# A change to a kernel

A Trainium2 kernel in raw Bass. Each change is traced through the code before it is run; then its result is given, and at the end why.

## The inputs

From the reference program:

~~~python
kernel_name = 'mk_adaln_ffn_d1_seqx_r8_919c57'
~~~

The reference program's inputs, by name, type and shape:

~~~text
x: float32 [16, 128, 128]
fside_Bx1x1024x16_0: float32 [16, 1, 128, 16]
cond_1024: float32 [16, 128]
L0_cond_W: float32 [128, 128]
L0_cond_fc_bias: float32 [128]
L0_ffn_gate_w: float32 [16, 128]
L0_ffn_up_w: float32 [16, 512, 128]
L0_ffn_up_b: float32 [16, 512]
L0_ffn_gw: float32 [16, 512, 128]
L0_ffn_gb: float32 [16, 512]
L0_ffn_down_w: float32 [16, 128, 512]
L0_ffn_down_b: float32 [16, 128]
L0_ffn_sh_gate_w: float32 [256, 128]
L0_ffn_sh_up_w: float32 [256, 128]
L0_ffn_sh_down_w: float32 [128, 256]
~~~

## The kernel

This version passes the check below.

~~~python
from contextlib import ExitStack
import concourse.bass as bass
from concourse import mybir
ALU = mybir.AluOpType
ACT = mybir.ActivationFunctionType
AX_X = mybir.AxisListType.X
F32 = mybir.dt.float32
BF16 = mybir.dt.bfloat16
I32 = mybir.dt.int32
F32R = mybir.dt.float32r
F16 = mybir.dt.float16
I16 = mybir.dt.int16
P = 128
B = 16
T = B * P
R = 16
E = 16
CAP = T * 2 // E
CT = CAP // P
F = 512
FC = F // P
SH = 256
SC = SH // P
K = P // E
CH = T // K
HB = CH // P
ROW = P + E
UPPER = [4.0 ** (6 - n) for n in range(7)]
LOWER = [4.0 ** (7 - n) for n in range(8)]
STEPS = len(UPPER) + len(LOWER)
C_WT, C_COND, C_FCB = 0, 128, 144
C_FIRST = C_FCB + 1
C_GATE, C_ID, C_J, C_UNIT = C_FIRST, C_FIRST + 240, C_FIRST + 368, C_FIRST + 370
C_NEXT = C_UNIT + 3 * STEPS
C_N = C_NEXT + 3 * STEPS
WARM = 9
IN_STEPS = [0, 1, 2, 3, 4, 6, 7, 8, 9, 10, 11, 12, 13]
OUT_STEPS = [2, 3, 4, 5, 7, 8, 9, 10, 11, 12, 13, 14]
ROWS_STEPS = [1, 1, 2, 3, 4, 5, 10, 11]
ROWS_ORDER = [2, 1, 0, 3]
UPPER_STEPS, LOWER_STEPS = [6, 7], [8, 9, 10, 11]
GATE_AT = P - E
B_ONES, B_HALF, B_LOW, B_IOTA = 0, P, 2 * P, 3 * P
B_BLK = B_IOTA + P * B
B_NEG = B_BLK + E * B
B_N = B_NEG + E * B
V = 16
GROUPS = [(0, 1), (1, 1), (2, 2), (4, 2), (6, 4), (10, 4), (14, 2)]
GROUP_IN = {1: 3, 3: 4, 5: 5, 7: 6}
AHEAD = 4
ROWS_N, Y_N, OWN = 8, 4, 13
S_G, S_U, S_D = 0, SH, 2 * SH
S_N = 3 * SH
G_G, G_U, G_GB, G_UB = 0, F, 2 * F, 2 * F + FC
G_N = 2 * F + 2 * FC
def moe_program(nc, xT, fsT, cf, cb, shw, wgu, wd, down_b, out):
    ctx = ExitStack()
    with ctx:
        def sb(name, shape, dt=F32):
            return ctx.enter_context(nc.sbuf_tensor(name, shape, dt))
        def sem(name):
            return ctx.enter_context(nc.semaphore(name))
        table = nc.dram_tensor("h_and_scores", (T, ROW), F32, kind="Internal").ap()
        xT_sb = sb("xT_sb", [P, B, P])
        fs_sb = sb("fs_sb", [P, 4, P])
        cf_sb = sb("cf_sb", [P, C_N])
        cb_sb = sb("cb_sb", [P, B_IOTA + V * E + E * B], BF16)
        db_sb = sb("db_sb", [P, E, P])
        wgu_own = [sb(f"wgu{i}", [P, G_N]) for i in range(OWN)]
        wd_own = [sb(f"wd{i}", [P, FC, P]) for i in range(OWN)]
        biasT = sb("biasT", [P, B])
        weff = sb("weff", [P, B, P])
        hT = sb("hT", [P, T])
        hrow = sb("hrow", [P, B, ROW])
        score = sb("score", [P, CH])
        cand = sb("cand", [P, 3])
        place = sb("place", [P, 1])
        coarse_at = sb("coarse_at", [P, 1])
        place4 = sb("place4", [P, 1])
        passed = sb("passed", [P, 3])
        cnt = sb("cnt", [P, 4], BF16)
        warm = sb("warm", [P, P], BF16)
        spare = sb("spare", [P, 2])
        rank_cnt = sb("rank_cnt", [P, 3], BF16)
        ident16 = sb("ident16", [P, P], F16)
        thr = sb("thr", [P, 1])
        digits_of = sb("digits_of", [P, 2 * B, E], I16)
        digit = sb("digit", [P, V, E], I16)
        digit1 = sb("digit1", [P, V, 1], I16)
        number = sb("number", [P, B, E], F16)
        spread_at = {n: sb(f"spread_at{n}", [V * n, n, V // 2], F16) for n in (1, 2, 4)}
        tile_at = {n: sb(f"tile_at{n}", [V * n, CT], F16) for n in (1, 2, 4)}
        digit_is = [sb(f"digit_is{i}", [P, 2 * B * V * 4], F16) for i in range(2)]
        numbered = [sb(f"numbered{i}", [P, B * V * 4], F16) for i in range(2)]
        spread = sb("spread", [V * 4, 4, V // 2, V], F16)
        idx = sb("idx", [P, E, CT], I32)
        sh_silu = [sb(f"sh_silu{i}", [P, SH]) for i in range(2)]
        sh_act = [sb(f"sh_act{i}", [P, SH]) for i in range(2)]
        first = sb("first", [P, B, P])
        rows_all = sb("rows_all", [P, ROWS_N, CT, ROW])
        rows = [rows_all[:, i] for i in range(ROWS_N)]
        sh_sb = rows_all[:, 4:ROWS_N].rearrange("p i c o -> p (i c o)")[:, 0:S_N]
        weight = [sb(f"weight{i}", [P, CT]) for i in range(4)]
        x_hi = [sb(f"x_hi{i}", [P, CAP], F32R) for i in range(2)]
        x_lo = [sb(f"x_lo{i}", [P, CAP], F32R) for i in range(2)]
        w_hi = [sb(f"w_hi{i}", [P, 2 * F], F32R) for i in range(2)]
        w_lo = [sb(f"w_lo{i}", [P, 2 * F], F32R) for i in range(2)]
        silu = sb("silu", [P, FC, CAP])
        act_sb = [sb(f"act{i}", [P, FC, CAP]) for i in range(2)]
        y_raw = sb("y_raw", [P, CT, P])
        y_sb = [t[:].rearrange("p (c o) -> p c o", c=CT) for t in sh_silu + sh_act]
        words = [t[:].rearrange("p f c -> p (f c)") for t in (act_sb[0], act_sb[1], silu)]
        def scratch(buffer, at, n, dt=F32):
            size = n * (4 if dt == F32 else 2) // 4
            part = words[buffer][:, at:at + size]
            return part if dt == F32 else part.bitcast(dt)
        above, equal, zeros = [scratch(0, n * CH, CH) for n in range(3)]
        hits = scratch(0, 3 * CH, 2 * CH, BF16).rearrange("p (j c) -> p j c", j=2)
        ranks = scratch(1, 0, 2 * CH).rearrange("p (j c) -> p j c", j=2)
        signs = scratch(1, 2 * CH, CH)
        fine = scratch(1, 3 * CH, CH, mybir.dt.uint16)
        higher = scratch(1, 3 * CH + CH // 2, CH, BF16)
        slot = scratch(2, 0, CH, F16)
        place_of = scratch(2, CH // 2, CH, I16)
        flat = [t[:].rearrange("p b c -> p (b c)") for t in (weff, hrow)] + [hT[:]] + [
            t[:].rearrange("p b c -> p (b c)") for t in (xT_sb,)]
        wgu_sb = [t[:] for t in wgu_own] + [t[:, 0:G_N] for t in flat]
        wd_sb = [t[:] for t in wd_own] + [t[:, G_N:G_N + F].rearrange("p (f o) -> p f o", o=P) for t in flat]
        low_banks = ctx.enter_context(nc.psum_tensor("low_banks", [P, 4, 512], F32))
        high_banks = ctx.enter_context(nc.psum_tensor("high_banks", [P, 4, 512], F32))
        down_banks = low_banks[:, 1:3, :]
        bank = [low_banks[:, i, :] for i in range(4)] + [high_banks[:, i, :] for i in range(4)]
        WT = cf_sb[:, C_WT:C_WT + P]
        ident = cf_sb[:, C_ID:C_ID + P]
        token = cf_sb[:, C_J:C_J + 1]
        ones = cb_sb[:, B_ONES:B_ONES + P]
        half = cb_sb[:, B_HALF:B_HALF + P]
        thr16 = thr[:].bitcast(mybir.dt.uint16)
        halves = score[:].bitcast(mybir.dt.uint16).rearrange("p (c two) -> p c two", two=2)
        lower = cb_sb[:, B_LOW:B_LOW + P]
        from_one = cb_sb[:, B_IOTA:B_IOTA + V * E].rearrange("p (v e) -> p v e", e=E)
        block_at = cb_sb[:, B_IOTA + V * E:].rearrange("p (e b) -> p b e", b=B)
        ld_fs = [sem(f"ld_fs{n}") for n in range(4)]
        ld_wt, ld_cf, ld_cb, warm_ready = (
            sem("ld_wt"), sem("ld_cf"), sem("ld_cb"), sem("warm_ready"))
        ld_x = [sem(f"ld_x{g}") for g in range(4)]
        ld_sh, ld_db = sem("ld_sh"), sem("ld_db")
        ld_wgu = [sem(f"ld_wgu{i}") for i in range(E)]
        ld_wd = [sem(f"ld_wd{i}") for i in range(E)]
        bias_ready, lowrank_ready, weff_ready = sem("bias_ready"), sem("lowrank_ready"), sem("weff_ready")
        y_ready, h_ready, hrow_T = sem("y_ready"), sem("h_ready"), sem("hrow_T")
        hrow_ready = sem("hrow_ready")
        logits_ready, score_ready, scoreT, hscore_ready = (
            sem("logits_ready"), sem("score_ready"), sem("scoreT"), sem("hscore_ready"))
        counted, counted_act, summed, cand_ready, fine_ready, higher_ready = (
            sem("counted"), sem("counted_act"), sem("summed"), sem("cand_ready"), sem("fine_ready"),
            sem("higher_ready"))
        sh_gu, sh_silu_ready, sh_act_ready, sh_down, first_ready = (
            sem("sh_gu"), sem("sh_silu_ready"), sem("sh_act_ready"), sem("sh_down"), sem("first_ready"))
        rank_counted, offs_ready, slot_ready, slotT, chain = (
            sem("rank_counted"), sem("offs_ready"), sem("slot_ready"), sem("slotT"), sem("chain"))
        table_done = [sem(f"table_done{i}") for i in range(2)]
        first_done = [sem(f"first_done{i}") for i in range(2)]
        tables_ready, numbered_ready, grid_ready = sem("tables_ready"), sem("numbered_ready"), sem("grid_ready")
        spread_ready, idx_summed, idx_ready = sem("spread_ready"), sem("idx_summed"), sem("idx_ready")
        gathered = [sem(f"gathered{i}") for i in range(ROWS_N)]
        scattered = [sem(f"scattered{i}") for i in range(Y_N)]
        xin_T, x_hi_ready, x_lo_ready = sem("xin_T"), sem("x_hi_ready"), sem("x_lo_ready")
        w_hi_ready, w_lo_ready, w_lo_first = sem("w_hi_ready"), sem("w_lo_ready"), sem("w_lo_first")
        gu_ready, silu_ready, act_ready = sem("gu_ready"), sem("silu_ready"), sem("act_ready")
        down_ready, y_read, y_done = sem("down_ready"), sem("y_read"), sem("y_done")
        def landed(e, slots, each=16):
            return (e // slots + 1) * each
        def by_block(t, size):
            return t[:, 0:B * V * size].rearrange("p (b v e) -> p b v e", b=B, e=size)
        def by_digit(t, size):
            return t[:, 0:2 * B * V * size].rearrange("p (d v e) -> p d v e", d=2 * B, e=size)
        def group_of(e):
            return [n for n, (at, size) in enumerate(GROUPS) if at <= e < at + size][0]
        def index_bank(n):
            return bank[5] if n == 1 else bank[0]
        def low_at(g):
            return 4 if g else 0
        sh_bank = [bank[1], bank[7]]
        rows_bank = [bank[5], bank[6], bank[2], bank[3]]
        def shared_behind(n, finish, start):
            if n in IN_STEPS:
                start(IN_STEPS.index(n))
            if n in OUT_STEPS:
                finish(OUT_STEPS.index(n))
        def load_fs(queue, n):
            queue.dma_start(fs_sb[32 * n:32 * n + R, :, :], fsT.rearrange("r (g n) o -> r g n o", n=4)[:, :, n, :]
                            ).then_inc(ld_fs[n], 16)
        block = ctx.enter_context(nc.Block())
        @block.sync
        def _(sp):
            for n in range(2):
                load_fs(sp, n)
            for g in range(4):
                sp.dma_start(xT_sb[:, 4 * g:4 * g + 4, :], xT[:, 4 * g:4 * g + 4, :]).then_inc(ld_x[g], 16)
                if g == 1:
                    sp.dma_start(cf_sb[:, C_FIRST:], cf[:, C_FIRST:]).then_inc(ld_cf, 16)
            sp.dma_start(cb_sb[:, 0:B_IOTA + V * E], cb[:, 0:B_IOTA + V * E]).then_inc(ld_cb, 16)
            sp.dma_start(cb_sb[:, B_IOTA + V * E:], cb[:, B_BLK:B_BLK + E * B]).then_inc(ld_cb, 16)
            sp.dma_start(sh_sb[:], shw).then_inc(ld_sh, 16)
            def load_weights(e):
                sp.dma_start(wgu_sb[e], wgu[e]).then_inc(ld_wgu[e], 16)
                sp.dma_start(wd_sb[e], wd[e]).then_inc(ld_wd[e], 16)
            for e in range(2):
                load_weights(e)
            sp.dma_start(db_sb[:], down_b.partition_broadcast(P)).then_inc(ld_db, 16)
            for e in range(2, OWN):
                load_weights(e)
            sp.wait_ge(y_ready, B)
            load_weights(OWN)
            sp.wait_ge(hrow_ready, 4)
            sp.wait_ge(hscore_ready, 1)
            trows = table.rearrange("(b p) c -> p b c", p=P)
            for n in range(2):
                sp.dma_start(trows[:, 8 * n:8 * n + 8, :], hrow[:, 8 * n:8 * n + 8, :]).then_inc(table_done[n], 16)
            for n in range(2):
                sp.wait_ge(table_done[n], 16)
            load_weights(OWN + 1)
            orows = out.rearrange("b p c -> p b c")
            for n in range(2):
                sp.wait_ge(first_ready, 8 * (n + 1))
                sp.dma_start(orows[:, 8 * n:8 * n + 8, :], first[:, 8 * n:8 * n + 8, :]).then_inc(first_done[n], 16)
            sp.wait_ge(x_hi_ready, 2)
            for e in range(OWN + 2, E):
                load_weights(e)
            for e in range(E - Y_N, E):
                sp.wait_ge(scattered[e % Y_N], landed(e, Y_N, 16 * CT))
        @block.tensor
        def _(pe):
            def keep_warm(n, to=bank[7]):
                for _ in range(n):
                    pe.matmul(to, nc.const_aps.tensor(1.0, [P, P], BF16),
                              nc.const_aps.tensor(1.0, [P, to.shape[1]], BF16), start=True, stop=True)
            keep_warm(WARM)
            def low_rank(g):
                if g > 1:
                    pe.wait_ge(weff_ready, g)
                for n in range(4):
                    f = fs_sb[32 * n:32 * n + R, g, :]
                    mm = pe.matmul(bank[low_at(g) + n][:, g * P:(g + 1) * P], f, f, start=True, stop=True)
                mm.then_inc(lowrank_ready, 1)
            def project(g):
                pe.wait_ge(weff_ready, g + 1)
                pe.wait_ge(ld_x[g], 16)
                for b in range(4 * g, 4 * g + 4):
                    if g:
                        pe.wait_ge(h_ready, b - 3)
                    pe.matmul(bank[b % 4][:, g * P:(g + 1) * P], weff[:, b, :], xT_sb[:, b, :],
                              start=True, stop=True).then_inc(y_ready, 1)
            def logits(h):
                for j in range(K // 2):
                    k = 2 * j + h
                    pe.wait_ge(h_ready, HB * (k + 1))
                    at = C_GATE + GATE_AT - E * k + 2 * E * j
                    mm = pe.matmul(bank[4][2 * E * j:2 * E * (j + 1), 0:CH], cf_sb[:, at:at + 2 * E],
                                   hT[:, k * CH:(k + 1) * CH], start=(h == 0), stop=(h == 1))
                if h == 1:
                    mm.then_inc(logits_ready, 1)
            def h_rows(g):
                for b in range(4 * g, 4 * g + 4):
                    tr = pe.transpose(rows_bank[g][:, b % 4 * P:(b % 4 + 1) * P], hT[:, b * P:(b + 1) * P], ident)
                tr.then_inc(hrow_T, 1)
            for n in range(4):
                pe.wait_ge(ld_fs[n], 16)
            low_rank(0)
            low_rank(1)
            pe.wait_ge(weff_ready, 1)
            keep_warm(9, bank[3][:, 2 * P:])
            project(0)
            low_rank(2)
            project(1)
            low_rank(3)
            project(2)
            project(3)
            pe.wait_ge(ld_cf, 16)
            logits(0)
            logits(1)
            h_rows(ROWS_ORDER[0])
            def shared_in(t):
                if t > 1:
                    pe.wait_ge(sh_act_ready, t - 1)
                for c in range(2 * SC):
                    mm = pe.matmul(sh_bank[t % 2][:, c * P:(c + 1) * P], sh_sb[:, c * P:(c + 1) * P],
                                   hT[:, t * P:(t + 1) * P], start=True, stop=True)
                mm.then_inc(sh_gu, 1)
            def shared_out(t, chunks=range(SC)):
                if 0 in chunks:
                    if t:
                        pe.wait_ge(first_ready, t)
                    else:
                        pe.wait_ge(hrow_ready, 1)
                    pe.matmul(bank[2][:, 0:P], xT_sb[:, t, :], ident, start=True, stop=False)
                    pe.wait_ge(sh_act_ready, t + 1)
                for c in chunks:
                    mm = pe.matmul(bank[2][:, 0:P], sh_act[t % 2][:, c * P:(c + 1) * P],
                                   sh_sb[:, S_D + c * P:S_D + (c + 1) * P], start=False, stop=(c == SC - 1))
                if SC - 1 in chunks:
                    mm.then_inc(sh_down, 1)
            def sum_counts(n):
                pe.wait_ge(counted, n + 1)
                if n >= len(UPPER):
                    pe.wait_ge(higher_ready, 1)
                    pe.matmul(bank[0][:, 0:3], ones, cnt[:, 3:4].broadcast_to([P, 3]), start=True, stop=False)
                pe.matmul(bank[0][:, 0:2], ones, cnt[:, 0:2], start=n < len(UPPER), stop=n < len(UPPER))
                pe.wait_ge(counted_act, n + 1)
                pe.matmul(bank[0][:, 2:3], half, cnt[:, 2:3], start=n < len(UPPER), stop=True).then_inc(summed, 1)
            pe.wait_ge(ld_cb, 32)
            pe.wait_ge(ld_sh, 16)
            pe.wait_ge(score_ready, 1)
            for h in range(HB):
                tr = pe.transpose(bank[4][:, h * P:(h + 1) * P], score[:, h * P:(h + 1) * P], ident)
            tr.then_inc(scoreT, 1)
            h_rows(ROWS_ORDER[1])
            for n in range(STEPS):
                sum_counts(n)
                if n < 2:
                    h_rows(ROWS_ORDER[n + 2])
                if n - 1 in OUT_STEPS:
                    shared_out(OUT_STEPS.index(n - 1), [SC - 1])
                shared_behind(n, lambda t: shared_out(t, range(SC - 1)), shared_in)
            shared_out(len(OUT_STEPS) - 1, [SC - 1])
            shared_in(13)
            pe.wait_ge(rank_counted, 1)
            pe.matmul(bank[0][:, 8:10], lower, rank_cnt[:, 1:3], start=True, stop=False)
            pe.matmul(bank[0][:, 8:10], ones, rank_cnt[:, 0:2], start=False, stop=True).then_inc(offs_ready, 1)
            shared_out(12)
            pe.wait_ge(hrow_ready, 4)
            pe.wait_ge(slot_ready, 1)
            for h in range(HB):
                mm = pe.matmul(bank[3][:, h * P:(h + 1) * P], slot[:, h * P:(h + 1) * P], ident16[:],
                               start=True, stop=True)
            mm.then_inc(slotT, 1)
            shared_in(14)
            shared_out(13)
            def grid(n):
                pe.wait_ge(numbered_ready, n + 1)
                if n > 1:
                    pe.wait_ge(idx_ready, n if n > 2 else 1)
                size = GROUPS[n][1]
                for b in range(B):
                    at = slice(b * V * size, (b + 1) * V * size)
                    mm = pe.matmul(index_bank(n)[0:V * size, 0:V * size], digit_is[n % 2][:, at], numbered[n % 2][:, at],
                                   start=(b == 0), stop=(b == B - 1))
                mm.then_inc(grid_ready, 1)
            def columns(n):
                size = GROUPS[n][1]
                pe.wait_ge(spread_ready, n + 1)
                for e in range(size):
                    mm = pe.matmul(index_bank(n)[:, 256 + CT * e:256 + CT * (e + 1)],
                                   spread[0:V * size, e].rearrange("k h v -> k (h v)"), tile_at[size][:],
                                   start=True, stop=True)
                mm.then_inc(idx_summed, 1)
            def transpose_rows(e):
                pe.wait_ge(gathered[e % ROWS_N], landed(e, ROWS_N, 16 * CT))
                if e:
                    pe.wait_ge(x_lo_ready, e)
                for c in range(CT):
                    tr = pe.transpose(bank[3][:, c * P:(c + 1) * P], rows[e % ROWS_N][:, c, 0:P], ident)
                tr.then_inc(xin_T, 1)
            def gate_up(e, behind=()):
                p = e % 2
                pe.wait_ge(x_lo_ready, e + 1)
                if e:
                    pe.wait_ge(w_lo_ready, e * 2)
                else:
                    pe.wait_ge(w_lo_first, 2)
                for f in range(FC):
                    if e:
                        pe.wait_ge(act_ready, (e - 1) * FC + (f + 1))
                    for n in range(2):
                        w = slice(n * F + f * P, n * F + (f + 1) * P)
                        to = bank[4 + f][:, n * CAP:(n + 1) * CAP]
                        pe.matmul(to, w_hi[p][:, w], x_hi[p][:], start=True, stop=False)
                        pe.matmul(to, w_hi[p][:, w], x_lo[p][:], start=False, stop=False)
                        mm = pe.matmul(to, w_lo[p][:, w], x_hi[p][:], start=False, stop=True)
                    mm.then_inc(gu_ready, 1)
                    if behind and f == behind[0]:
                        behind[1](behind[2])
            def down(e, chunks=range(FC)):
                pe.wait_ge(ld_wd[e], 16)
                if e:
                    pe.wait_ge(y_read, e)
                for f in chunks:
                    pe.wait_ge(act_ready, e * FC + (f + 1))
                    for c in range(CT):
                        mm = pe.matmul(down_banks[:, c, 0:P], act_sb[e % 2][:, f, c * P:(c + 1) * P],
                                       wd_sb[e][:, f, :], start=(f == 0), stop=(f == FC - 1))
                        if e == E - 1 and f == FC - 1:
                            mm.then_inc(down_ready, 1)
                if e < E - 1 and FC - 1 in chunks:
                    mm.then_inc(down_ready, 1)
            pe.wait_ge(tables_ready, 1)
            grid(0)
            columns(0)
            shared_in(15)
            grid(1)
            shared_out(14, [0])
            columns(1)
            shared_out(14, [1])
            keep_warm(2, bank[6])
            shared_out(15)
            keep_warm(2, bank[6])
            transpose_rows(0)
            grid(2)
            pe.wait_ge(first_ready, B)
            gate_up(0, (0, columns, 2))
            down(0, range(0, 2))
            transpose_rows(1)
            down(0, range(2, FC))
            for e in range(1, E):
                gate_up(e)
                if e in GROUP_IN:
                    grid(GROUP_IN[e])
                if e + 1 < E:
                    transpose_rows(e + 1)
                down(e)
                if e in GROUP_IN:
                    columns(GROUP_IN[e])
        @block.scalar
        def _(act):
            act.dma_start(cf_sb[:, 0:C_FIRST], cf[:, 0:C_FIRST]).then_inc(ld_wt, 16)
            for n in range(2, 4):
                load_fs(act, n)
            act.wait_ge(warm_ready, 1)
            act.activation(spare[:, 0:1], warm[:, 0:1], ACT.Gelu)
            act.wait_ge(bias_ready, 1)
            for b in range(B):
                act.wait_ge(y_ready, b + 1)
                act.activation(hT[:, b * P:(b + 1) * P], bank[b % 4][:, b // 4 * P:(b // 4 + 1) * P],
                               ACT.Gelu, bias=biasT[:, b:b + 1]).then_inc(h_ready, 1)
            def upper_weights(e, n):
                if n == 0:
                    act.wait_ge(ld_wgu[e], 16)
                    if e >= 2:
                        act.wait_ge(gu_ready, (e - 1) * FC)
                act.activation(w_hi[e % 2][:, n * F:(n + 1) * F], wgu_sb[e][:, n * F:(n + 1) * F], ACT.Copy
                               ).then_inc(w_hi_ready, 1)
            act.wait_ge(logits_ready, 1)
            act.activation(score[:], bank[4][:, 0:CH], ACT.Sigmoid).then_inc(score_ready, 1)
            act.wait_ge(score_ready, 1)
            def count_third(n):
                act.wait_ge(cand_ready, n + 1)
                if n:
                    act.wait_ge(summed, n)
                if n == len(UPPER):
                    act.wait_ge(fine_ready, 1)
                with nc.allow_low_precision(reason="integers up to 256"):
                    data = halves[:, :, 1] if n < len(UPPER) else fine[:]
                    act.activation(signs[:], data, ACT.Sign,
                                   bias=cand[:, 2:3], accum_out=cnt[:, 2:3]).then_inc(counted_act, 1)
            def shared_read(t):
                act.wait_ge(sh_gu, t + 1)
                if t > 1:
                    act.wait_ge(sh_act_ready, t - 1)
                act.activation(sh_silu[t % 2][:], sh_bank[t % 2][:, 0:SH], ACT.Silu).then_inc(sh_silu_ready, 1)
            def shared_y(t):
                act.wait_ge(sh_down, t + 1)
                act.activation(first[:, t, :], bank[2][:, 0:P], ACT.Copy).then_inc(first_ready, 1)
            def copy_rows(g, blocks):
                act.wait_ge(hrow_T, 1 + ROWS_ORDER.index(g))
                return act.activation(hrow[:, 4 * g + blocks.start:4 * g + blocks.stop, 0:P],
                                      rows_bank[g][:, blocks.start * P:blocks.stop * P].rearrange(
                                          "p (b o) -> p b o", o=P), ACT.Copy)
            count_third(0)
            act.activation(spare[:, 1:2], warm[:, 0:1], ACT.Silu)
            for n in range(1, STEPS):
                count_third(n)
                shared_behind(n - 1, shared_y, shared_read)
                for m in range(len(ROWS_STEPS)):
                    if ROWS_STEPS[m] == n:
                        part = copy_rows(ROWS_ORDER[m // 2], slice(m % 2 * 2, m % 2 * 2 + 2))
                        if m % 2:
                            part.then_inc(hrow_ready, 1)
                if n in UPPER_STEPS:
                    upper_weights(0, UPPER_STEPS.index(n))
                if n == 1:
                    act.wait_ge(scoreT, 1)
                    act.activation(hrow[:, :, P:ROW].rearrange("p (k h) e -> p h k e", h=HB),
                                   bank[4][:, 0:CH].rearrange("p (h k e) -> p h k e", h=HB, k=K), ACT.Copy
                                   ).then_inc(hscore_ready, 1)
            shared_behind(STEPS - 1, shared_y, shared_read)
            for n in range(2):
                upper_weights(1, n)
            shared_read(13)
            shared_y(12)
            shared_read(14)
            shared_y(13)
            shared_read(15)
            shared_y(14)
            shared_y(15)
            def read_rows(e):
                act.wait_ge(gathered[e % ROWS_N], landed(e, ROWS_N, 16 * CT))
                act.activation(weight[e % 4][:], rows[e % ROWS_N][:, :, P + e], ACT.Copy)
                act.wait_ge(xin_T, e + 1)
                if e >= 2:
                    act.wait_ge(gu_ready, (e - 1) * FC)
                act.activation(x_hi[e % 2][:], bank[3][:, 0:CAP], ACT.Copy).then_inc(x_hi_ready, 1)
            def silus(e):
                for f in range(FC):
                    act.wait_ge(gu_ready, e * FC + (f + 1))
                    if e:
                        act.wait_ge(act_ready, (e - 1) * FC + (f + 1))
                    act.activation(silu[:, f, :], bank[4 + f][:, 0:CAP], ACT.Silu,
                                   bias=wgu_sb[e][:, G_GB + f:G_GB + f + 1]).then_inc(silu_ready, 1)
            def scaled(e):
                if e >= Y_N:
                    act.wait_ge(scattered[e % Y_N], landed(e - Y_N, Y_N, 16 * CT))
                for c in range(CT):
                    if e < E - 1:
                        if c == 0:
                            act.wait_ge(y_read, e + 1)
                    else:
                        act.wait_ge(y_read, e + 1 + c)
                    y = act.activation(y_sb[e % Y_N][:, c, :], y_raw[:, c, :], ACT.Copy,
                                       scale=weight[e % 4][:, c:c + 1])
                    if c == CT - 1 or e == E - 1:
                        y.then_inc(y_done, 1)
            read_rows(0)
            for e in range(E):
                silus(e)
                if e == 0:
                    upper_weights(e + 2, 0)
                if e + 1 < E:
                    read_rows(e + 1)
                if 0 < e < E - 2:
                    upper_weights(e + 2, 0)
                if e + 2 < E:
                    upper_weights(e + 2, 1)
                scaled(e)
        @block.gpsimd
        def _(pool):
            def gather(e, c):
                if c == 0:
                    pool.wait_ge(idx_ready, group_of(e) + 1)
                    if e >= ROWS_N:
                        pool.wait_ge(x_hi_ready, e - ROWS_N + 1)
                pool.indirect_dma_start(rows[e % ROWS_N][:, c, :], None, table,
                                        bass.IndirectOffsetOnAxis(ap=idx[:, e, c:c + 1], axis=0)
                                        ).then_inc(gathered[e % ROWS_N], 16)
            def scatter(e):
                if e:
                    pool.wait_ge(scattered[(e - 1) % Y_N], landed(e - 1, Y_N, 16 * CT))
                for c in range(CT):
                    if c == 0 or e == E - 1:
                        pool.wait_ge(y_done, e + 1 + c)
                    pool.indirect_dma_start(out.rearrange("b p c -> (b p) c"),
                                            bass.IndirectOffsetOnAxis(ap=idx[:, e, c:c + 1], axis=0),
                                            y_sb[e % Y_N][:, c, :], None, compute_op=ALU.add
                                            ).then_inc(scattered[e % Y_N], 16)
            for m, n in enumerate(LOWER_STEPS):
                w = slice(m * CAP, (m + 1) * CAP)
                pool.wait_ge(w_hi_ready, m // 2 + 1)
                pool.wait_ge(cand_ready, n + 1)
                part = pool.tensor_tensor(w_lo[0][:, w], wgu_sb[0][:, w], w_hi[0][:, w], ALU.subtract)
                if m % 2:
                    part.then_inc(w_lo_first, 1)
            for n in range(2):
                pool.wait_ge(table_done[n], 16)
            tiles = [(e, c) for e in range(E) for c in range(CT)]
            for e, c in tiles[:CT * AHEAD]:
                gather(e, c)
            for n in range(2):
                pool.wait_ge(first_done[n], 16)
            at = CT * AHEAD
            for e in range(E):
                scatter(e)
                ahead = 2
                for g, c in tiles[at:at + ahead]:
                    gather(g, c)
                at += ahead
        @block.vector
        def _(dve):
            linked = [0]
            def link(ins):
                linked[0] += 1
                ins.then_inc(chain, 1)
                dve.wait_ge(chain, linked[0])
            dve.memset(warm[:], 0.0).then_inc(warm_ready, 1)
            dve.memset(zeros[:], 0.0)
            dve.memset(rank_cnt[:], 0.0)
            dve.wait_ge(ld_wt, 16)
            dve.tensor_scalar(biasT[:], cf_sb[:, C_COND:C_COND + B], cf_sb[:, C_FCB:C_FCB + 1], None, ALU.add
                              ).then_inc(bias_ready, 1)
            for g in range(4):
                dve.wait_ge(lowrank_ready, g + 1)
                dve.scalar_tensor_tensor(weff[:, 4 * g:4 * g + 4, :],
                                         (high_banks if low_at(g) else low_banks)[:, :, g * P:(g + 1) * P],
                                         1.0 / (P * R),
                                         WT[:, None, :].broadcast_to([P, 4, P]), ALU.mult, ALU.add
                                         ).then_inc(weff_ready, 1)
            dve.wait_ge(ld_cf, 16)
            link(dve.tensor_copy(cand[:], cf_sb[:, C_NEXT:C_NEXT + 3]))
            dve.engine_nop().then_inc(cand_ready, 1)
            dve.wait_ge(ld_cb, 32)
            dve.tensor_scalar(number[:], block_at, token, None, ALU.add)
            dve.tensor_scalar(digit[:], from_one, -1.0, None, ALU.add)
            dve.tensor_scalar(digit1[:], from_one[:, :, 0:1], -1.0, None, ALU.add)
            for size in (1, 2, 4):
                half = V // 2 * size
                with nc.allow_low_precision(reason="zeros and ones"):
                    dve.tensor_reduce(tile_at[size][:], ident[0:V * size, 0:V * size].rearrange(
                        "k (c q) -> k c q", c=CT), AX_X, ALU.add)
                last = dve.tensor_tensor(spread_at[size][:],
                                         ident[0:V * size, 0:half].rearrange("k (h e) -> k e h", e=size),
                                         ident[0:V * size, half:2 * half].rearrange("k (h e) -> k e h", e=size),
                                         ALU.add)
            last.then_inc(tables_ready, 1)
            dve.tensor_copy(ident16[:], ident)
            def shared_mul(t):
                dve.wait_ge(sh_silu_ready, t + 1)
                if t > 1:
                    dve.wait_ge(sh_down, t - 1)
                dve.tensor_tensor(sh_act[t % 2][:], sh_silu[t % 2][:], sh_bank[t % 2][:, SH:2 * SH], ALU.mult
                                  ).then_inc(sh_act_ready, 1)
            def lower_weights(e, n):
                dve.wait_ge(w_hi_ready, e * 2 + (n + 1))
                dve.tensor_tensor(w_lo[e % 2][:, n * F:(n + 1) * F], wgu_sb[e][:, n * F:(n + 1) * F],
                                  w_hi[e % 2][:, n * F:(n + 1) * F], ALU.subtract).then_inc(w_lo_ready, 1)
            dve.wait_ge(score_ready, 1)
            for n in range(STEPS):
                upper = n < len(UPPER)
                data = halves[:, :, 1] if upper else fine[:]
                first_step = n in (0, len(UPPER))
                last_step = n in (len(UPPER) - 1, STEPS - 1)
                if n == len(UPPER):
                    dve.tensor_scalar(higher[:], halves[:, :, 1], coarse_at[:], None, ALU.is_gt, ALU.add,
                                      accum_out=cnt[:, 3:4]).then_inc(higher_ready, 1)
                for j in range(2):
                    c = dve.tensor_scalar(hits[:, j, :], data, cand[:, j:j + 1], -CH / 2, ALU.is_ge, ALU.add,
                                          accum_out=cnt[:, j:j + 1])
                c.then_inc(counted, 1)
                if not first_step:
                    link(dve.tensor_scalar(place4[:], place[:], 4.0, None, ALU.mult))
                if n - 2 in IN_STEPS:
                    shared_mul(IN_STEPS.index(n - 2))
                dve.wait_ge(summed, n + 1)
                link(dve.tensor_scalar(passed[:], bank[0][:, 0:3], float(CAP - T // 2),
                                       0.0 if first_step else place4[:], ALU.is_ge, ALU.add,
                                       accum_out=place[:]))
                if not last_step:
                    unit = C_UNIT + 3 * n
                    nxt = C_NEXT + 3 * (n + 1)
                    dve.scalar_tensor_tensor(cand[:], cf_sb[:, unit:unit + 3], place[:],
                                             cf_sb[:, nxt:nxt + 3], ALU.mult, ALU.add).then_inc(cand_ready, 1)
                    dve.wait_ge(cand_ready, n + 2)
                elif upper:
                    dve.scalar_tensor_tensor(fine[:], halves[:, :, 1], place[:], halves[:, :, 0], ALU.is_equal,
                                             ALU.mult).then_inc(fine_ready, 1)
                    dve.tensor_copy(coarse_at[:], place[:])
                    dve.tensor_copy(thr16[:, 1:2], place[:])
                    nxt = C_NEXT + 3 * (n + 1)
                    dve.tensor_copy(cand[:], cf_sb[:, nxt:nxt + 3]).then_inc(cand_ready, 1)
                    dve.wait_ge(cand_ready, n + 2)
            link(dve.tensor_copy(thr16[:, 0:1], place[:]))
            dve.tensor_scalar(above[:], score[:], thr[:], None, ALU.is_gt)
            link(dve.tensor_scalar(equal[:], score[:], thr[:], None, ALU.is_equal))
            dve.tensor_tensor_scan(ranks[:, 0, :], above[:], zeros[:], 0.0, ALU.add, ALU.add)
            link(dve.tensor_tensor_scan(ranks[:, 1, :], equal[:], zeros[:], 0.0, ALU.add, ALU.add))
            dve.tensor_copy(rank_cnt[:, 1:3], ranks[:, :, CH - 1]).then_inc(rank_counted, 1)
            shared_mul(B - 4)
            dve.wait_ge(offs_ready, 1)
            dve.scalar_tensor_tensor(above[:], ranks[:, 0, :], bank[0][:, 8:9], above[:], ALU.add, ALU.mult)
            link(dve.scalar_tensor_tensor(equal[:], ranks[:, 1, :], bank[0][:, 9:10], equal[:], ALU.add, ALU.mult))
            dve.tensor_tensor(slot[:], above[:], equal[:], ALU.add).then_inc(slot_ready, 1)
            shared_mul(13)
            dve.wait_ge(slotT, 1)
            link(dve.tensor_scalar(place_of[:], bank[3][:, 0:CH], -1.0, None, ALU.add))
            dve.tensor_scalar(digits_of[:, 0:B].rearrange("p b e -> p (b e)"), place_of[:], 4, None,
                              ALU.logical_shift_right)
            link(dve.tensor_scalar(digits_of[:, B:2 * B].rearrange("p b e -> p (b e)"), place_of[:], V - 1, None,
                                   ALU.bitwise_and))
            def digit_hots(n):
                at, size = GROUPS[n]
                shape = [P, 2 * B, V, size]
                if n > 1:
                    dve.wait_ge(grid_ready, n - 1)
                link(dve.tensor_tensor(by_digit(digit_is[n % 2], size),
                                       digits_of[:, :, None, at:at + size].broadcast_to(shape),
                                       (digit1 if size == 1 else digit)[:, None, :, 0:size].broadcast_to(shape),
                                       ALU.is_equal))
            def number_hots(n):
                at, size = GROUPS[n]
                dve.tensor_tensor(by_block(numbered[n % 2], size), by_digit(digit_is[n % 2], size)[:, B:2 * B],
                                  number[:, :, None, at:at + size].broadcast_to([P, B, V, size]), ALU.mult
                                  ).then_inc(numbered_ready, 1)
            def spread_grid(n):
                size = GROUPS[n][1]
                shape = [V * size, size, V // 2, V]
                dve.wait_ge(grid_ready, n + 1)
                if n:
                    dve.wait_ge(idx_summed, n)
                dve.tensor_tensor(spread[0:V * size, 0:size],
                                  index_bank(n)[0:V * size, 0:V * size].rearrange("k (v e) -> k e v", e=size)[
                                      :, :, None, :].broadcast_to(shape),
                                  spread_at[size][:, :, :, None].broadcast_to(shape), ALU.mult
                                  ).then_inc(spread_ready, 1)
            def indices(n):
                at, size = GROUPS[n]
                dve.wait_ge(idx_summed, n + 1)
                dve.tensor_copy(idx[:, at:at + size, :], index_bank(n)[:, 256:256 + CT * size].rearrange(
                    "p (e c) -> p e c", c=CT)).then_inc(idx_ready, 1)
            def gated(e, chunks=range(FC)):
                for f in chunks:
                    dve.wait_ge(silu_ready, e * FC + (f + 1))
                    if e >= 2 and f == 0:
                        dve.wait_ge(down_ready, e - 1)
                    dve.scalar_tensor_tensor(act_sb[e % 2][:, f, :], bank[4 + f][:, CAP:2 * CAP],
                                             wgu_sb[e][:, G_UB + f:G_UB + f + 1], silu[:, f, :],
                                             ALU.add, ALU.mult).then_inc(act_ready, 1)
            def lower_rows(e):
                dve.wait_ge(x_hi_ready, e + 1)
                dve.tensor_tensor(x_lo[e % 2][:], bank[3][:, 0:CAP], x_hi[e % 2][:], ALU.subtract
                                  ).then_inc(x_lo_ready, 1)
            def biased(e):
                if e:
                    dve.wait_ge(y_done, e)
                if e < E - 1:
                    dve.wait_ge(down_ready, e + 1)
                    dve.tensor_tensor(y_raw[:], down_banks[:, :, 0:P],
                                      db_sb[:, e:e + 1, :].broadcast_to([P, CT, P]), ALU.add).then_inc(y_read, 1)
                    return
                for c in range(CT):
                    dve.wait_ge(down_ready, e + 1 + c)
                    dve.tensor_tensor(y_raw[:, c, :], down_banks[:, c, 0:P], db_sb[:, e, :], ALU.add
                                      ).then_inc(y_read, 1)
            digit_hots(0)
            number_hots(0)
            shared_mul(14)
            spread_grid(0)
            indices(0)
            digit_hots(1)
            number_hots(1)
            spread_grid(1)
            indices(1)
            shared_mul(15)
            digit_hots(2)
            number_hots(2)
            for n in range(2):
                lower_weights(1, n)
            dve.wait_ge(ld_db, 16)
            lower_rows(0)
            spread_grid(2)
            indices(2)
            for e in range(E):
                gated(e)
                if e == 1:
                    lower_weights(2, 0)
                if e + 1 < E:
                    lower_rows(e + 1)
                if e == 1:
                    lower_weights(2, 1)
                if e in GROUP_IN:
                    spread_grid(GROUP_IN[e])
                if 0 < e < E - 2:
                    lower_weights(e + 2, 0)
                biased(e)
                if e in GROUP_IN:
                    indices(GROUP_IN[e])
                if 0 < e < E - 2:
                    lower_weights(e + 2, 1)
                if e + 1 in GROUP_IN:
                    digit_hots(GROUP_IN[e + 1])
                    number_hots(GROUP_IN[e + 1])
def kernel(x, fside_Bx1x1024x16_0, cond_1024, L0_cond_W, L0_cond_fc_bias, L0_ffn_gate_w, L0_ffn_up_w, L0_ffn_up_b,
           L0_ffn_gw, L0_ffn_gb, L0_ffn_down_w, L0_ffn_down_b, L0_ffn_sh_gate_w, L0_ffn_sh_up_w, L0_ffn_sh_down_w):
    import ml_dtypes
    import numpy as np
    import concourse.bacc as bacc
    from concourse.bass_utils import run_bass_kernel_spmd
    f32 = np.float32
    p = np.arange(P)
    cf = np.zeros((P, C_N), f32)
    cf[:, C_WT:C_WT + P] = np.transpose(L0_cond_W)
    cf[:, C_COND:C_COND + B] = np.transpose(cond_1024)
    cf[:, C_FCB] = L0_cond_fc_bias
    cf[:, C_GATE + GATE_AT:C_GATE + GATE_AT + E] = np.transpose(L0_ffn_gate_w)
    cf[:, C_ID:C_ID + P] = np.eye(P)
    cf[:, C_J] = p
    cf[:, C_J + 1] = -p
    for n in range(STEPS):
        unit = (UPPER + LOWER)[n]
        cf[:, C_UNIT + 3 * n:C_UNIT + 3 * n + 3] = unit, unit, -unit
        cf[:, C_NEXT + 3 * n:C_NEXT + 3 * n + 3] = unit, 2 * unit, 0.5 - 3 * unit
    cb = np.zeros((P, B_N), f32)
    same = p[:, None] % E == p[None, :] % E
    cb[:, B_ONES:B_ONES + P] = same
    cb[:, B_HALF:B_HALF + P] = 0.5 * same
    cb[:, B_LOW:B_LOW + P] = same & (p[:, None] // E < p[None, :] // E)
    cb[:, B_IOTA:B_IOTA + P * B] = np.repeat(p + 1, B)
    cb[:, B_BLK:B_BLK + E * B] = np.tile((P * np.arange(B)).reshape(K, HB).T.ravel(), E)
    cb[:, B_NEG:B_NEG + E * B] = -cb[:, B_BLK:B_BLK + E * B]
    cb = cb.astype(ml_dtypes.bfloat16)
    def down_layout(w):
        h = w.shape[-1]
        v = np.swapaxes(np.asarray(w), -1, -2)
        v = v.reshape(v.shape[:-2] + (h // P, P, P))
        return np.ascontiguousarray(np.moveaxis(v, -3, -2))
    def bias_layout(v):
        return np.moveaxis(np.asarray(v).reshape(E, FC, P), 1, 2)
    arrays = {
        "xT": np.ascontiguousarray(np.transpose(x, (2, 0, 1))),
        "fsT": np.ascontiguousarray(np.transpose(np.asarray(fside_Bx1x1024x16_0)[:, 0], (2, 0, 1))),
        "cf": cf,
        "cb": cb,
        "shw": np.concatenate([np.transpose(L0_ffn_sh_gate_w), np.transpose(L0_ffn_sh_up_w),
                               down_layout(L0_ffn_sh_down_w).reshape(P, SH)], axis=1),
        "wgu": np.concatenate([np.swapaxes(np.asarray(L0_ffn_gw), 1, 2), np.swapaxes(np.asarray(L0_ffn_up_w), 1, 2),
                               bias_layout(L0_ffn_gb), bias_layout(L0_ffn_up_b)], axis=2),
        "wd": down_layout(L0_ffn_down_w),
        "down_b": np.ascontiguousarray(L0_ffn_down_b),
    }
    nc = bacc.Bacc("TRN2", target_bir_lowering=False, num_devices=1)
    args = [nc.dram_tensor(f"in_{n}", a.shape, mybir.dt.from_np(a.dtype), kind="ExternalInput").ap()
            for n, a in arrays.items()]
    out = nc.dram_tensor("out_0", (B, P, P), F32, kind="ExternalOutput").ap()
    moe_program(nc, *args, out)
    r = run_bass_kernel_spmd(nc, [{f"in_{n}": a for n, a in arrays.items()}], core_ids=[0])
    return r.results[0]["out_0"]
~~~

## The check

Each version is built for the chip and then run in the instruction-level simulator with its race detector on. The run must end, and the outputs must be finite and agree with the reference within bounds. A version can fail by a data race, a semaphore race, a deadlock, NaN or inf, wrong values, a read of memory that it has not written, or a refusal by the build. The simulator fills memory that was never written with NaN and refuses most reads of bytes that still belong to an earlier tile.

## Change 1, to the kernel above

~~~diff
--- before.py
+++ after.py
@@ -143,6 +143,7 @@
         ld_fs = [sem(f"ld_fs{n}") for n in range(4)]
         ld_wt, ld_cf, ld_cb, warm_ready = (
             sem("ld_wt"), sem("ld_cf"), sem("ld_cb"), sem("warm_ready"))
+        grids_ready = sem("grids_ready")
         ld_x = [sem(f"ld_x{g}") for g in range(4)]
         ld_sh, ld_db = sem("ld_sh"), sem("ld_db")
         ld_wgu = [sem(f"ld_wgu{i}") for i in range(E)]
@@ -330,6 +331,7 @@
             pe.matmul(bank[0][:, 8:10], ones, rank_cnt[:, 0:2], start=False, stop=True).then_inc(offs_ready, 1)
             shared_out(12)
             pe.wait_ge(hrow_ready, 4)
+            pe.wait_ge(grids_ready, 1)
             pe.wait_ge(slot_ready, 1)
             for h in range(HB):
                 mm = pe.matmul(bank[3][:, h * P:(h + 1) * P], slot[:, h * P:(h + 1) * P], ident16[:],
@@ -552,6 +554,21 @@
                                             bass.IndirectOffsetOnAxis(ap=idx[:, e, c:c + 1], axis=0),
                                             y_sb[e % Y_N][:, c, :], None, compute_op=ALU.add
                                             ).then_inc(scattered[e % Y_N], 16)
+            pool.memset(warm[:], 0.0).then_inc(warm_ready, 1)
+            pool.memset(zeros[:], 0.0)
+            pool.memset(rank_cnt[:], 0.0)
+            pool.wait_ge(ld_cf, 16)
+            pool.wait_ge(ld_cb, 32)
+            pool.tensor_scalar(number[:], block_at, token, None, ALU.add)
+            pool.tensor_scalar(digit[:], from_one, -1.0, None, ALU.add)
+            pool.tensor_scalar(digit1[:], from_one[:, :, 0:1], -1.0, None, ALU.add)
+            for size in (1, 2, 4):
+                half = V // 2 * size
+                pool.tensor_tensor(spread_at[size][:],
+                                   ident[0:V * size, 0:half].rearrange("k (h e) -> k e h", e=size),
+                                   ident[0:V * size, half:2 * half].rearrange("k (h e) -> k e h", e=size),
+                                   ALU.add)
+            pool.tensor_copy(ident16[:], ident).then_inc(grids_ready, 1)
             for m, n in enumerate(LOWER_STEPS):
                 w = slice(m * CAP, (m + 1) * CAP)
                 pool.wait_ge(w_hi_ready, m // 2 + 1)
@@ -580,9 +597,6 @@
                 linked[0] += 1
                 ins.then_inc(chain, 1)
                 dve.wait_ge(chain, linked[0])
-            dve.memset(warm[:], 0.0).then_inc(warm_ready, 1)
-            dve.memset(zeros[:], 0.0)
-            dve.memset(rank_cnt[:], 0.0)
             dve.wait_ge(ld_wt, 16)
             dve.tensor_scalar(biasT[:], cf_sb[:, C_COND:C_COND + B], cf_sb[:, C_FCB:C_FCB + 1], None, ALU.add
                               ).then_inc(bias_ready, 1)
@@ -594,27 +608,15 @@
                                          WT[:, None, :].broadcast_to([P, 4, P]), ALU.mult, ALU.add
                                          ).then_inc(weff_ready, 1)
             dve.wait_ge(ld_cf, 16)
-            link(dve.tensor_copy(cand[:], cf_sb[:, C_NEXT:C_NEXT + 3]))
-            dve.engine_nop().then_inc(cand_ready, 1)
-            dve.wait_ge(ld_cb, 32)
-            dve.tensor_scalar(number[:], block_at, token, None, ALU.add)
-            dve.tensor_scalar(digit[:], from_one, -1.0, None, ALU.add)
-            dve.tensor_scalar(digit1[:], from_one[:, :, 0:1], -1.0, None, ALU.add)
+            dve.tensor_copy(cand[:], cf_sb[:, C_NEXT:C_NEXT + 3]).then_inc(cand_ready, 1)
             for size in (1, 2, 4):
-                half = V // 2 * size
                 with nc.allow_low_precision(reason="zeros and ones"):
-                    dve.tensor_reduce(tile_at[size][:], ident[0:V * size, 0:V * size].rearrange(
+                    last = dve.tensor_reduce(tile_at[size][:], ident[0:V * size, 0:V * size].rearrange(
                         "k (c q) -> k c q", c=CT), AX_X, ALU.add)
-                last = dve.tensor_tensor(spread_at[size][:],
-                                         ident[0:V * size, 0:half].rearrange("k (h e) -> k e h", e=size),
-                                         ident[0:V * size, half:2 * half].rearrange("k (h e) -> k e h", e=size),
-                                         ALU.add)
             last.then_inc(tables_ready, 1)
-            dve.tensor_copy(ident16[:], ident)
+            dve.wait_ge(cand_ready, 1)
             def shared_mul(t):
                 dve.wait_ge(sh_silu_ready, t + 1)
-                if t > 1:
-                    dve.wait_ge(sh_down, t - 1)
                 dve.tensor_tensor(sh_act[t % 2][:], sh_silu[t % 2][:], sh_bank[t % 2][:, SH:2 * SH], ALU.mult
                                   ).then_inc(sh_act_ready, 1)
             def lower_weights(e, n):
@@ -659,6 +661,7 @@
             link(dve.tensor_copy(thr16[:, 0:1], place[:]))
             dve.tensor_scalar(above[:], score[:], thr[:], None, ALU.is_gt)
             link(dve.tensor_scalar(equal[:], score[:], thr[:], None, ALU.is_equal))
+            dve.wait_ge(grids_ready, 1)
             dve.tensor_tensor_scan(ranks[:, 0, :], above[:], zeros[:], 0.0, ALU.add, ALU.add)
             link(dve.tensor_tensor_scan(ranks[:, 1, :], equal[:], zeros[:], 0.0, ALU.add, ALU.add))
             dve.tensor_copy(rank_cnt[:, 1:3], ranks[:, :, CH - 1]).then_inc(rank_counted, 1)
~~~

### Trace

1. Hunks in order.
 - New semaphore `grids_ready`.
 - PE: `pe.wait_ge(grids_ready, 1)` before the slot transposes into bank[3], which read `ident16`.
 - Pool: writes `warm`, `zeros`, `rank_cnt`, waits `ld_cf` 16 and `ld_cb` 32, writes `number`, `digit`, `digit1`, `spread_at` (three sizes), `ident16`; `warm_ready` on the first, `grids_ready` on the last.
 - DVE: three memsets removed.
 - DVE: the linked `cand` copy and nop become one copy that increments `cand_ready`; the `ld_cb` wait and the table writes go; `tables_ready` moves to the last `tensor_reduce`; `dve.wait_ge(cand_ready, 1)` comes after it. `shared_mul` loses `dve.wait_ge(sh_down, t - 1)`.
 - DVE: `dve.wait_ge(grids_ready, 1)` before the scans.

2. Semaphore budget. Adding up the declarations gives roughly 108 names with the new one, against the 256 on the core that the Trainium skill (overview) names, of which some are reserved. There is room.

3. `warm`. Its readers are the two ACT activations on `warm[:, 0:1]`; both follow `act.wait_ge(warm_ready, 1)`. The increment sits on the Pool memset itself, Pool's first instruction, which waits for nothing. No other writer remains.

4. Does one `grids_ready` increment on the `ident16` copy stand for every earlier Pool write? The GPSIMD page of the Trainium skill says that consecutive Pool instructions are no barrier between the eight cores, but also that each core takes instruction N+1 only after its share of N, and that completion requires all eight cores with writes drained. The final copy spans 128 partitions, so its completion follows every core's share of the memsets, `number`, `digit`, `digit1` and `spread_at`. Does any added Pool instruction read what another wrote? Inputs are only `cb_sb` and `cf_sb`, so the warned hazard has no pair to act on.

5. Inputs of the Pool block. `block_at` and `from_one` lie in the two `cb_sb` DMAs, each adding 16 to `ld_cb`; 32 means both. `token` (C_J) and `ident` (C_ID) lie past C_FIRST, which the SP DMA on `ld_cf` fills. All SBUF, no PSUM operand. Slices: size 1 gives ident[0:16, 0:8] and [8:16]; size 4 gives [0:64, 0:32] and [32:64], viewed k,8,4 to k,4,8, matching `spread_at[4]` of [64, 4, 8]. `block_at` is p,16,16 as is `number`. Values: `number` up to 1920+127 = 2047, exact in fp16; digits 0..15 in int16. The adds are elementwise with fp32 arithmetic, the same expressions as the removed ones, and the outputs are not accumulations.

6. The name `half` in the Pool function is local there; PE's `half` closure over the bf16 constant is another scope. In DVE its only uses were in the removed lines.

7. `zeros` is words 512..767 of `act_sb[0]`; `above` is 0..255, `equal` 256..511, `hits` 768..1023. A late Pool memset therefore cannot overwrite DVE's `hits`. The scans read `zeros` after DVE's `grids_ready` wait. Later, `gated(0)` overwrites it on DVE, well after that wait.

8. `rank_cnt`. Pool zeroes columns 0..2; DVE writes 1:3 after the `grids_ready` wait, so write-after-write is ordered. PE reads columns 0:2 and 1:3 after `rank_counted`, incremented behind that same DVE wait, so column 0 is covered transitively.

9. `number`, `digit`, `digit1` and `spread_at` are read by `digit_hots`, `number_hots` and `spread_grid`, all later on DVE than the wait. `ident16` has one reader, PE's slot matmul, after its own wait. `tile_at` is read in `columns` after `tables_ready`, whose increment is now on the size-4 reduce; VectorE is strict FIFO by the PSUM page, and the smaller reduces precede it.

10. `cand`. The VectorE page warns that a same-engine read of a [P,1] scalar goes stale without a semaphore. First reader: `hits` at n=0 with `cand[:, j:j + 1]`; before it stands `dve.wait_ge(cand_ready, 1)`, and the increment is on the copy. ACT's `count_third(0)` waits for 1 as well. At n=0 DVE's next increment makes 2, matched by `wait_ge(cand_ready, 2)`; counts are as before. `link` counts dynamically, so one fewer link shifts `chain` consistently. DVE itself reads no `cb_sb` any more, so its dropped `ld_cb` wait guards nothing left on that queue; PE has its own.

11. The removed `sh_down` wait: can `shared_mul(t)` overwrite `sh_act[t % 2]` while PE's `shared_out(t-2)` still reads it? PE alone does not order this: at step 2 it runs `shared_out(0, [0])`, then `shared_in(2)` raising `sh_gu`, and chunk 1 of `shared_out(0)` comes only at step 3. So `sh_gu` 3 precedes the last read. The remaining gate is `dve.wait_ge(sh_silu_ready, 3)`, raised by ACT's `shared_read(2)`. ACT calls `shared_behind(2, shared_y, shared_read)`: finish first, hence `shared_y(0)` with `act.wait_ge(sh_down, 1)` before `shared_read(2)`. `sh_down` 1 is on the last chunk's matmul. The chain is PE's last read, ACT's wait, silu, DVE.

12. Must that hold for every t? Step of shared_y(t-2) against shared_read(t): t=2: 2/2, t=3: 3/3, t=4: 4/4, t=5: 5/6, t=6: 7/7, t=7: 8/8, t=8: 9/9, t=9: 10/10, t=10: 11/11, t=11: 12/12, t=12: 13/13. On ties finish runs first. Tail: shared_y(11) at step 14, then `shared_read(13)`, `shared_y(12)`, `shared_read(14)`, `shared_y(13)`, `shared_read(15)`. Every read(t) follows the wait for `sh_down` t-1, the very value removed.

13. Other effects of that wait. `shared_mul` reads sh_bank (bank 1 or 7) after ACT's read of the same bank completed, through `sh_silu_ready`; PE rewrites that bank only after `sh_act_ready` t-1. No bank pair opens up.

14. Cycles. `grids_ready` depends on two input DMA semaphores only, both issued by SP before any SP wait. Pool then reaches its `w_hi_ready` and `cand_ready` waits as before; `w_hi_ready` comes from ACT, whose start depends on `warm_ready` with no return edge. `w_lo_first` still follows its own four subtracts.

15. Weighing: the riskiest spot is the write to `sh_act` without `sh_down`, closed by `act.wait_ge(sh_down, t + 1)` in `shared_y`, which ACT runs before `shared_read(t+2)`. The new Pool-written `zeros`, closed by `dve.wait_ge(grids_ready, 1)`, is second. The residue is a builder limit on Pool's `tensor_scalar` dtypes, for which no printed line gives grounds. The version is expected to pass.

Verdict before the run: it passes the check (chance of passing: 88 in 100).

### Result

The version failed with a data race.

~~~text
RaceCondition: Single-core race (core 0)
WRITE(sh_act0) without proper synchronization with prior op READ(sh_act0) which is PE instruction #99, but this WRITE is only synchronized with PE instructions through #98.
Prior Instruction I-261 :  PE Matmult out=[dt.float32@low_banks_set+1024:[[2048, 128], [1, 128]]] in=[dt.float32@rows_all_set+1792:[[2304, 128], [1, 128]], dt.float32@sh_act0_set+128:[[256, 128], [1, 128]]] start_tensor_calc=False stop_tensor_calc=True tile_size=(128, 128) tile_position=(0, 0)  update:S[sh_down]++1
Current Instruction I-2300 : DVE TensorTensor wait:S[sh_silu_ready]>=3 out=[dt.float32@sh_act0_set:[[256, 128], [1, 256]]] in=[dt.float32@sh_silu0_set:[[256, 128], [1, 256]], dt.float32@low_banks_set+768:[[2048, 128], [1, 256]]] op=AluOpType.mult  update:S[sh_act_ready]++1
~~~

## Trying a fix

The message sets DVE I-2300, the `shared_mul(2)` write of `sh_act0` behind `sh_silu_ready` >= 3, against PE I-261, chunk 1 of `shared_out(0)`, which raises `sh_down`. DVE is ordered only through PE #98; the read is #99. Steps 11 and 12 misread `shared_behind`: it runs `start` before `finish`. So ACT does `shared_read(2)`, raising `sh_silu_ready` to 3, before `shared_y(0)` waits for `sh_down`. The same tie leaves t = 2, 3, 4 and 6 to 12 uncovered; only t = 5 and 13 to 15 are ordered. The deleted `dve.wait_ge(sh_down, t - 1)` set this off. With two `sh_act` buffers, a repair has to put PE's last read before the write for every t. Restoring that wait does so; swapping the calls in `shared_behind` would also reorder PE.

~~~diff
--- before.py
+++ after.py
@@ -618,4 +618,6 @@
             def shared_mul(t):
                 dve.wait_ge(sh_silu_ready, t + 1)
+                if t > 1:
+                    dve.wait_ge(sh_down, t - 1)
                 dve.tensor_tensor(sh_act[t % 2][:], sh_silu[t % 2][:], sh_bank[t % 2][:, SH:2 * SH], ALU.mult
                                   ).then_inc(sh_act_ready, 1)
~~~

`sh_down` t - 1 sits on the last chunk of `shared_out(t - 2)`, so each reuse of `sh_act` follows its read. For t = 2, PE raises it at step 3, while DVE waits at step 4 before needing `summed` 5, after its `counted` increment; no cycle arises. The remaining risk is a fault in the moved Pool setup that the race hid, but its readers stand behind `warm_ready` or `grids_ready`. A pass is likely. Chance of passing: 93 in 100.

The patched version passed the check.

The pass confirms that the restored wait removes the reported race and that no second fault lay behind it in the simulator; the patched version was not run on a chip. It cures the fault for every t. For t = 5 and 13 to 15 the wait repeats an order that ACT already gives. It gives up that one deletion and keeps the rest of the change. The deletion of the wait was not run alone, but the passing version differs from the failing one in those two lines only.

## Why change 1 failed

The rule comes from the message: a DVE write that reuses `sh_act[t % 2]` has to be ordered after PE's last read of `shared_out(t - 2)`. Before the change, `dve.wait_ge(sh_down, t - 1)` gave that order directly.

DVE's other PE waits do not replace it. At n=4 its last one was for `summed` 4, the increment of `sum_counts(3)`, and the next PE matmul is `shared_out(0, [1])`.

A chip is exposed too: the Trainium skill's overview says engines synchronise only through semaphores and that unsynchronised access to the same memory is a real hazard. How often PE would lose was not measured.

The trace in hindsight. Step 11 asked the right question and found that `sh_gu` 3 precedes the last read, then closed it falsely: "finish first, hence `shared_y(0)` with `act.wait_ge(sh_down, 1)` before `shared_read(2)`". The order matches the parameter list `(n, finish, start)`, but the body tests `if n in IN_STEPS:` and calls `start` first. The same slip put PE's `shared_out(0, [0])` before `shared_in(2)`.

Step 12 repeats it: "On ties finish runs first." Its table is right, but in ten of its eleven rows, all but t=5, the steps tie, so ACT's wait comes after the read. "Every read(t) follows the wait" is therefore false, and step 15 rests on it. Step 2's count of 108 semaphores is right.

To carry over. When a removed wait is said to be implied by another engine's program order, read the body of the helper that sets that order, not its parameter list, and check the rows where both calls fall in the same step.
